# Reordering of the numerator and denominator recurrence scans, with their neighbouring stages, in the vector engine's per-chunk step

A Trainium2 kernel in raw Bass, reviewed for correctness before it was run.

## The reference

~~~python
import numpy as np
import jax
import jax.numpy as jnp
def _softmax(x, axis=-1):
    return jax.nn.softmax(x, axis=axis)
def _gelu(x):
    return jax.nn.gelu(x, approximate=True)
def _silu(x):
    return jax.nn.silu(x)
def _sigmoid(x):
    return jax.nn.sigmoid(x)
def _layernorm(x, axis=-1, eps=1e-05):
    m = jnp.mean(x, axis=axis, keepdims=True)
    v = jnp.var(x, axis=axis, keepdims=True)
    return (x - m) / jnp.sqrt(v + eps)
def _scatter_add(tgt, idx, src, axis=0):
    return tgt.at[idx].add(src)
def _segment_sum(src, seg, n):
    return jax.ops.segment_sum(src, seg, n)
kernel_name = 'mk_seq_postln_d1_jaxref_r8_7a7bdb'
def setup_inputs(seed: int=0):
    np.random.seed(seed)
    _w = jnp.asarray
    def _L0_attn_setup():
        import jax, jax.numpy as jnp
        import numpy as np
        import math
        N_EMBD = 128
        N_LAYER = 24
        LAYER_ID = 12
        B, T = (8, 256)
        def _init_params():
            C = N_EMBD
            ratio_0_to_1 = LAYER_ID / (N_LAYER - 1)
            ratio_1_to_almost0 = 1.0 - LAYER_ID / N_LAYER
            h = np.arange(C, dtype=np.float64)
            decay_speed = -5.0 + 8.0 * (h / (C - 1)) ** (0.7 + 1.3 * ratio_0_to_1)
            zigzag = ((np.arange(C) + 1) % 3 - 1) * 0.5
            time_first = np.ones(C) * math.log(0.3) + zigzag
            xline = (np.arange(C, dtype=np.float64) / C).reshape(1, 1, C)
            time_mix_k = xline ** ratio_1_to_almost0
            time_mix_v = xline ** ratio_1_to_almost0 + 0.3 * ratio_0_to_1
            time_mix_r = xline ** (0.5 * ratio_1_to_almost0)
            f32 = lambda a: jnp.asarray(a, dtype=jnp.float32)
            return (f32(decay_speed), f32(time_first), f32(time_mix_k), f32(time_mix_v), f32(time_mix_r))
        def _wkv(w, u, k, v):
            kT = jnp.swapaxes(k, 0, 1)
            vT = jnp.swapaxes(v, 0, 1)
            def step(carry, kv_t):
                p, q, o = carry
                kt, vt = kv_t
                no = jnp.maximum(o, u + kt)
                A = jnp.exp(o - no)
                Bc = jnp.exp(u + kt - no)
                y = (A * p + Bc * vt) / (A * q + Bc)
                no2 = jnp.maximum(w + o, kt)
                A2 = jnp.exp(w + o - no2)
                B2 = jnp.exp(kt - no2)
                return ((A2 * p + B2 * vt, A2 * q + B2, no2), y)
            z = jnp.zeros(k.shape[::2], dtype=k.dtype)
            init = (z, z, jnp.full_like(z, -1e+38))
            _, yT = jax.lax.scan(step, init, (kT, vT))
            return jnp.swapaxes(yT, 0, 1)
        key = jax.random.key(seed)
        kx, kk, kv, kr, ko = jax.random.split(key, 5)
        C = N_EMBD
        scale = 1.0 / np.sqrt(C)
        time_decay, time_first, tmk, tmv, tmr = _init_params()
        return {'x': jax.random.normal(kx, (B, T, C), dtype=jnp.float32), 'time_decay': time_decay, 'time_first': time_first, 'time_mix_k': tmk, 'time_mix_v': tmv, 'time_mix_r': tmr, 'W_key': jax.random.uniform(kk, (C, C), jnp.float32, -scale, scale), 'W_value': jax.random.uniform(kv, (C, C), jnp.float32, -scale, scale), 'W_receptance': jax.random.uniform(kr, (C, C), jnp.float32, -scale, scale), 'W_output': jax.random.uniform(ko, (C, C), jnp.float32, -scale, scale)}
    _L0_attn_in = _L0_attn_setup()
    def _L0_ffn_setup():
        import jax, jax.numpy as jnp
        import numpy as np
        D = 128
        F = 4 * D
        E = 8
        NS = 2
        TOP_K = 2
        B, S = (2, 128)
        key = jax.random.key(seed)
        ks = jax.random.split(key, 7)
        w = 1.0 / np.sqrt(D)
        wf = 1.0 / np.sqrt(F)
        return {'x': jax.random.normal(ks[0], (B, S, D), jnp.float32), 'centroids': jax.random.normal(ks[1], (E, D), jnp.float32) * w, 'routing_bias': jnp.zeros((E,), jnp.float32), 'Wfc_r': jax.random.normal(ks[2], (E, F, D), jnp.float32) * w, 'Wproj_r': jax.random.normal(ks[3], (E, D, F), jnp.float32) * wf, 'Wfc_sh': jax.random.normal(ks[4], (NS, F, D), jnp.float32) * w, 'Wproj_sh': jax.random.normal(ks[5], (NS, D, F), jnp.float32) * wf}
    _L0_ffn_in = _L0_ffn_setup()
    _d = {'L0_attn_x': _L0_attn_in['x'], 'L0_attn_time_decay': _L0_attn_in['time_decay'], 'L0_attn_time_first': _L0_attn_in['time_first'], 'L0_attn_time_mix_k': _L0_attn_in['time_mix_k'], 'L0_attn_time_mix_v': _L0_attn_in['time_mix_v'], 'L0_attn_time_mix_r': _L0_attn_in['time_mix_r'], 'L0_attn_W_key': _L0_attn_in['W_key'], 'L0_attn_W_value': _L0_attn_in['W_value'], 'L0_attn_W_receptance': _L0_attn_in['W_receptance'], 'L0_attn_W_output': _L0_attn_in['W_output'], 'L0_ffn_centroids': _L0_ffn_in['centroids'], 'L0_ffn_routing_bias': _L0_ffn_in['routing_bias'], 'L0_ffn_Wfc_r': _L0_ffn_in['Wfc_r'], 'L0_ffn_Wproj_r': _L0_ffn_in['Wproj_r'], 'L0_ffn_Wfc_sh': _L0_ffn_in['Wfc_sh'], 'L0_ffn_Wproj_sh': _L0_ffn_in['Wproj_sh']}
    _x0 = _d['L0_attn_x']
    _d['L0_attn_x'] = jax.random.normal(jax.random.fold_in(jax.random.key(seed), 1), (4, 1024, 128), dtype=_x0.dtype)
    del _x0
    return _d
def reference(L0_attn_x, L0_attn_time_decay, L0_attn_time_first, L0_attn_time_mix_k, L0_attn_time_mix_v, L0_attn_time_mix_r, L0_attn_W_key, L0_attn_W_value, L0_attn_W_receptance, L0_attn_W_output, L0_ffn_centroids, L0_ffn_routing_bias, L0_ffn_Wfc_r, L0_ffn_Wproj_r, L0_ffn_Wfc_sh, L0_ffn_Wproj_sh):
    def _L0_attn_ref(x, time_decay, time_first, time_mix_k, time_mix_v, time_mix_r, W_key, W_value, W_receptance, W_output):
        import jax, jax.numpy as jnp
        import numpy as np
        import math
        N_EMBD = 128
        N_LAYER = 24
        LAYER_ID = 12
        B, T = (8, 256)
        def _init_params():
            C = N_EMBD
            ratio_0_to_1 = LAYER_ID / (N_LAYER - 1)
            ratio_1_to_almost0 = 1.0 - LAYER_ID / N_LAYER
            h = np.arange(C, dtype=np.float64)
            decay_speed = -5.0 + 8.0 * (h / (C - 1)) ** (0.7 + 1.3 * ratio_0_to_1)
            zigzag = ((np.arange(C) + 1) % 3 - 1) * 0.5
            time_first = np.ones(C) * math.log(0.3) + zigzag
            xline = (np.arange(C, dtype=np.float64) / C).reshape(1, 1, C)
            time_mix_k = xline ** ratio_1_to_almost0
            time_mix_v = xline ** ratio_1_to_almost0 + 0.3 * ratio_0_to_1
            time_mix_r = xline ** (0.5 * ratio_1_to_almost0)
            f32 = lambda a: jnp.asarray(a, dtype=jnp.float32)
            return (f32(decay_speed), f32(time_first), f32(time_mix_k), f32(time_mix_v), f32(time_mix_r))
        def _wkv(w, u, k, v):
            kT = jnp.swapaxes(k, 0, 1)
            vT = jnp.swapaxes(v, 0, 1)
            def step(carry, kv_t):
                p, q, o = carry
                kt, vt = kv_t
                no = jnp.maximum(o, u + kt)
                A = jnp.exp(o - no)
                Bc = jnp.exp(u + kt - no)
                y = (A * p + Bc * vt) / (A * q + Bc)
                no2 = jnp.maximum(w + o, kt)
                A2 = jnp.exp(w + o - no2)
                B2 = jnp.exp(kt - no2)
                return ((A2 * p + B2 * vt, A2 * q + B2, no2), y)
            z = jnp.zeros(k.shape[::2], dtype=k.dtype)
            init = (z, z, jnp.full_like(z, -1e+38))
            _, yT = jax.lax.scan(step, init, (kT, vT))
            return jnp.swapaxes(yT, 0, 1)
        xx = jnp.concatenate([jnp.zeros_like(x[:, :1]), x[:, :-1]], axis=1)
        xk = x * time_mix_k + xx * (1.0 - time_mix_k)
        xv = x * time_mix_v + xx * (1.0 - time_mix_v)
        xr = x * time_mix_r + xx * (1.0 - time_mix_r)
        k = jnp.einsum('btc,dc->btd', xk, W_key)
        v = jnp.einsum('btc,dc->btd', xv, W_value)
        r = jnp.einsum('btc,dc->btd', xr, W_receptance)
        sr = jax.nn.sigmoid(r)
        w = -jnp.exp(time_decay)
        wkv = _wkv(w, time_first, k, v)
        return jnp.einsum('btc,dc->btd', sr * wkv, W_output)
    def _L0_ffn_ref(x, centroids, routing_bias, Wfc_r, Wproj_r, Wfc_sh, Wproj_sh):
        import jax, jax.numpy as jnp
        import numpy as np
        D = 128
        F = 4 * D
        E = 8
        NS = 2
        TOP_K = 2
        B, S = (2, 128)
        raw = jnp.einsum('bsd,ed->bse', x, centroids)
        routing_scores = jax.nn.sigmoid(raw)
        balanced = jax.nn.sigmoid(raw + routing_bias)
        _, top_idx = jax.lax.top_k(balanced, TOP_K)
        gathered = jnp.take_along_axis(routing_scores, top_idx, axis=-1)
        top_w = jax.nn.softmax(gathered, axis=-1)
        combine = jnp.sum(jax.nn.one_hot(top_idx, E, dtype=x.dtype) * top_w[..., None], axis=-2)
        h_sh = jax.nn.gelu(jnp.einsum('bsd,nfd->bsnf', x, Wfc_sh), approximate=False)
        shared_out = jnp.einsum('bsnf,ndf->bsd', h_sh, Wproj_sh)
        h_r = jax.nn.gelu(jnp.einsum('bsd,efd->bsef', x, Wfc_r), approximate=False)
        expert_out = jnp.einsum('bsef,edf->bsed', h_r, Wproj_r)
        routed_out = jnp.einsum('bsed,bse->bsd', expert_out, combine)
        return x + shared_out + routed_out
    x = L0_attn_x
    x = _layernorm(x + _L0_attn_ref(x, L0_attn_time_decay, L0_attn_time_first, L0_attn_time_mix_k, L0_attn_time_mix_v, L0_attn_time_mix_r, L0_attn_W_key, L0_attn_W_value, L0_attn_W_receptance, L0_attn_W_output), axis=-1)
    x = _layernorm(x + _L0_ffn_ref(x, L0_ffn_centroids, L0_ffn_routing_bias, L0_ffn_Wfc_r, L0_ffn_Wproj_r, L0_ffn_Wfc_sh, L0_ffn_Wproj_sh), axis=-1)
    return x
_drawn_inputs = setup_inputs
def setup_inputs(seed=0):
    import zlib
    import numpy as np
    out = dict(_drawn_inputs(seed))
    spreads = {'L0_ffn_routing_bias': (0.0, 0.1)}
    factors = {'L0_attn_time_first': 2.888, 'L0_attn_time_mix_k': 2.853, 'L0_attn_time_mix_r': 4.188}
    for name, (base, spread) in spreads.items():
        noise = np.random.default_rng([zlib.crc32(name.encode()), seed]).standard_normal(out[name].shape)
        drawn = base * np.exp(spread * noise) if base else spread * noise
        out[name] = jnp.asarray(drawn.astype(out[name].dtype))
    for name, factor in factors.items():
        out[name] = (out[name] * factor).astype(out[name].dtype)
    return out
~~~

## The kernel before

This version passed the check below.

Parts that the change does not touch are left out, as marked.

~~~python
from contextlib import ExitStack
import numpy as np
import concourse.bass as bass
from concourse import mybir
ALU = mybir.AluOpType
ACT = mybir.ActivationFunctionType
AX_X = mybir.AxisListType.X
F32 = mybir.dt.float32
F16 = mybir.dt.float16
I32 = mybir.dt.int32
U32 = mybir.dt.uint32
P = 128
B, T, C = 4, 1024, 128
TOKENS = B * T
CH = 512
TILES = CH // P
CHUNKS = TOKENS // CH
HALVES = T // CH
NT = TOKENS // P
E = 8
NS = 2
TOP_K = 2
FF = 512
FC = FF // P
SF = NS * FC
UT = 256
UH = UT // P
CAP = TOKENS + UT
ROW = 2 * C + 2
DUMP = E * CAP
UNITS = (TOP_K * TOKENS + E * (UT - 1)) // UT
RING = 4
BODY = 2 * RING
assert (UNITS + 1) % BODY == 0
EXPERT_BITS = E.bit_length() - 1
EPS = 1e-5
RSQRT_LINKS = 8
SW = 64.0
SX = 64.0
SH = 16.0
# ... lines 41 to 53 left out
FIRST_UNITS = [Unit(0, j) for j in range(1, BODY)]
LAST_UNIT = Unit((UNITS + 1) // BODY - 1, BODY - 1)
PASSES = (UNITS + 1) // BODY
LAST0, LAST1 = (Chunk(CHUNKS // 2 - 1, i) for i in range(2))
def build(nc, xT, w_att, vecs, w_sh, w_rt, cent, bias, kf, kh, kid, out):
    ctx = ExitStack()
    with ctx:
        def sb(name, shape, dt=F32):
            return ctx.enter_context(nc.sbuf_tensor(name, shape, dt))
        def sem(name):
            return ctx.enter_context(nc.semaphore(name))
        sorted_x = nc.dram_tensor("sorted_x", (DUMP + UT, ROW), F16, kind="Internal").ap()
        routed_y = nc.dram_tensor("routed_y", (TOKENS * TOP_K, C), F32, kind="Internal").ap()
# ... lines 67 to 177 left out
        ps = ctx.enter_context(nc.psum_tensor("ps", [P, 8, 512], F32))
        K, V, R, ATT = (ps[:, i, :] for i in range(4))
        HID = [hid[i // 2][:, i % 2 * CH:(i % 2 + 1) * CH] for i in range(4)]
        TR = ps[:, 4, :].bitcast(F16).rearrange("p (s n) -> p s n", s=2)
        FCB = [ps[:, 5 + i, :] for i in range(2)]
        Y = ps[:, 7, :]
        LOGIT = ps[:, 3, 0:TILES * E]
        RANK = ps[:, 2, 64:64 + TILES * E]
        TOTAL = ps[:, 2, 128:128 + E]
        FCU = [ps[:, 2 * i:2 * i + 2, :].rearrange("p b n -> p (b n)") for i in range(2)]
        TRU = [ps[:, 4 + i, 0:UT].bitcast(F16).rearrange("p (s n) -> p s n", s=2) for i in range(2)]
        YU = [ps[:, 6 + i, 0:UH * C] for i in range(2)]
# ... lines 190 to 293 left out
        def _(sp):
# ... lines 295 to 344 left out
            for n in range(CHUNKS):
                if n < CHUNKS - 2:
                    sp.wait_ge(fin_done, (n + 1) * TILES)
                elif n == CHUNKS - 2:
                    sp.wait_ge(fin_done, (n + 1) * TILES - 1)
                    sp.wait_ge(fin_last, 1)
# ... lines 351 to 644 left out
            def roots(n):
                act.wait_ge(f_var, n + 1)
                nc.scalar.activation(root[:, :], var_e[:, :], ACT.Sqrt).then_inc(f_root, 1)
            def finish(n, i):
                act.wait_ge(f_norm, n * 2 + 2)
                k = n * 2 + i
                if k >= 4:
                    act.wait_ge(stored[k % 4], k // 4 * 16)
                for t in range(TILES - 1 if k == CHUNKS - 2 else TILES):
                    j = i * TILES + t
                    nc.scalar.activation(fin[k % 4][:, t, :], total[n][:, j, :], ACT.Identity,
                                         bias=f_shift[n % 2][:, j:j + 1], scale=f_rstd[n % 2][:, j:j + 1]).then_inc(fin_done, 1)
            roots(0)
            for n in range(CHUNKS // 2):
                finish(n, 0)
                if n < CHUNKS // 2 - 1:
                    finish(n, 1)
                    roots(n + 1)
        @block.vector
        def _(dve):
            v = nc.vector
            def per_tile(x):
                return x.rearrange("p (t e) -> p t e", e=E)
            def scan_max(c):
                S = state[c.par]
                if c.par == 1:
                    dve.wait_ge(o_done, c.n)
                    v.tensor_copy(S[:, 0, 0:1], state[0][:, 0, CH:CH + 1]).then_inc(carried, 1)
                    dve.wait_ge(carried, c.half + 1)
                dve.wait_ge(k_ready, c.n + 1)
                v.tensor_tensor_scan(S[:, 0, 1:CH + 1], w_row[:, :], K, S[:, 0, 0:1], ALU.add, ALU.max).then_inc(o_done, 1)
                dve.wait_ge(o_done, c.n + 1)
                v.scalar_tensor_tensor(out=diff[:, 0, :], in0=S[:, 0, 0:CH], scalar=neg_w[:, 0:1], in1=K,
                                       op0=ALU.add, op1=ALU.subtract).then_inc(diff_done, 1)
                v.scalar_tensor_tensor(out=diff[:, 1, :], in0=K, scalar=vec[:, 1:2], in1=S[:, 0, 0:CH],
                                       op0=ALU.add, op1=ALU.subtract).then_inc(diff_done, 1)
            def values_state(c):
                dve.wait_ge(v_ready, c.n + 1)
                dve.wait_ge(exp_state, c.n + 1)
                v.tensor_tensor(b2v[:, :], V, expd[:, 0, 0, :], ALU.mult).then_inc(b2v_done, 1)
            def values_out(c):
                dve.wait_ge(exp_out, c.n + 1)
                v.tensor_tensor(bv[:, :], V, expd[:, 1, 1, :], ALU.mult).then_inc(bv_done, 1)
            def scan_p(c):
                S = state[c.par]
                if c.par == 1:
                    dve.wait_ge(q_done, c.n)
                    v.tensor_copy(S[:, 1:3, 0:1], state[0][:, 1:3, CH:CH + 1]).then_inc(sums_carried, 1)
                    dve.wait_ge(sums_carried, c.half + 1)
                dve.wait_ge(b2v_done, c.n + 1)
                v.tensor_tensor_scan(S[:, 1, 1:CH + 1], expd[:, 1, 0, :], b2v[:, :], S[:, 1, 0:1], ALU.mult, ALU.add).then_inc(p_done, 1)
            def scan_q(c):
                S = state[c.par]
                v.tensor_tensor_scan(S[:, 2, 1:CH + 1], expd[:, 1, 0, :], expd[:, 0, 0, :], S[:, 2, 0:1], ALU.mult, ALU.add).then_inc(q_done, 1)
            def old_part(c):
                dve.wait_ge(q_done, c.n + 1)
                v.tensor_tensor(aq[:, :], state[c.par][:, 2, 0:CH], expd[:, 0, 1, :], ALU.mult).then_inc(aq_done, 1)
            def denominators(c):
                dve.wait_ge(aq_done, c.n + 1)
                v.tensor_tensor(den[:, :], aq[:, :], expd[:, 1, 1, :], ALU.add).then_inc(den_done, 1)
            def join(c):
                dve.wait_ge(gate_done, c.n + 1)
                dve.wait_ge(den_done, c.n + 1)
                v.scalar_tensor_tensor(out=both[:, :], in0=exp_r[:, :], scalar=1.0, in1=den[:, :],
                                       op0=ALU.add, op1=ALU.mult).then_inc(both_done, 1)
            def gated_out(c, q):
                dve.wait_ge(both_done, c.n + 1)
                for i in range(2):
                    half = slice(i * CH // 2, (i + 1) * CH // 2)
                    v.reciprocal(inverse[:, half], both[:, half]).then_inc(inverse_done, 1)
                    if i == 0:
                        dve.wait_ge(num_done, c.n + 1)
                    elif q is not None:
                        choose_max(q)
                    dve.wait_ge(inverse_done, c.n * 2 + i + 1)
                    v.tensor_tensor(gated[:, half], num[:, half], inverse[:, half], ALU.mult).then_inc(gated_done, 1)
            def moments(n, w, eps, bst_s, mv_s, var_s):
                dve.wait_ge(bst_s, n * w + w)
                v.tensor_tensor(ln_d[:, 0:w], bst[:, 0:w, 1], bst[:, 0:w, 4], ALU.subtract).then_inc(mv_s, 1)
                v.tensor_tensor(ln_s[:, 0:w], bst[:, 0:w, 2], bst[:, 0:w, 5], ALU.add).then_inc(mv_s, 1)
                v.tensor_tensor(ln_m[:, 0:w], bst[:, 0:w, 1], bst[:, 0:w, 4], ALU.add).then_inc(mv_s, 1)
                dve.wait_ge(mv_s, n * 5 + 1)
                v.tensor_tensor(ln_q[:, 0:w], ln_d[:, 0:w], ln_d[:, 0:w], ALU.mult).then_inc(mv_s, 1)
                dve.wait_ge(mv_s, n * 5 + 2)
                v.tensor_scalar(ln_e[:, 0:w], ln_s[:, 0:w], 1.0 / C, eps, ALU.mult, ALU.add).then_inc(mv_s, 1)
                dve.wait_ge(mv_s, n * 5 + 5)
                v.scalar_tensor_tensor(out=var_e[:, 0:w], in0=ln_q[:, 0:w], scalar=0.25, in1=ln_e[:, 0:w],
                                       op0=ALU.mult, op1=ALU.add).then_inc(var_s, 1)
            def rsqrt(c, rs_s, norm_s, between):
                done = [0]
                def link(ins):
                    ins.then_inc(rs_s, 1)
                    if done[0] < len(between):
                        between[done[0]]()
                    done[0] += 1
                    dve.wait_ge(rs_s, c.n * RSQRT_LINKS + done[0])
                dve.wait_ge(var_done, c.n + 1)
                link(v.tensor_scalar(root[:, 0:TILES].bitcast(I32), var_e[:, 0:TILES].bitcast(I32), -0.5, float(0x5f3759df),
                                     ALU.mult, ALU.add))
                y, var, square, part = (x[:, 0:TILES] for x in (root, var_e, rs_a, rs_b))
                link(v.tensor_tensor(square, y, y, ALU.mult))
                link(v.scalar_tensor_tensor(out=part, in0=square, scalar=-0.5, in1=var, op0=ALU.mult, op1=ALU.mult))
                link(v.scalar_tensor_tensor(out=y, in0=part, scalar=1.5, in1=y, op0=ALU.add, op1=ALU.mult))
                link(v.tensor_tensor(square, y, y, ALU.mult))
                link(v.tensor_tensor(part, square, var, ALU.mult))
                link(v.tensor_scalar(square, part, 0.375, -1.25, ALU.mult, ALU.add))
                link(v.tensor_tensor(square, square, part, ALU.mult))
                last = v.scalar_tensor_tensor(out=rstd[:, 0:TILES], in0=square, scalar=1.875, in1=y, op0=ALU.add, op1=ALU.mult)
                last.then_inc(norm_s, 1)
                dve.wait_ge(norm_s, c.n * 2 + 1)
                v.scalar_tensor_tensor(out=shift[:, 0:TILES], in0=ln_m[:, 0:TILES], scalar=-0.5, in1=rstd[:, 0:TILES],
                                       op0=ALU.mult, op1=ALU.mult).then_inc(norm_s, 1)
            def norm_stats(c):
                dve.wait_ge(att_ready, c.n + 1)
                for t in range(TILES):
                    v.bn_stats(bst[:, t, :], ATT[:, t * P:(t + 1) * P]).then_inc(bst_done, 1)
                moments(c.n, TILES, EPS, bst_done, mv_done, var_done)
            def split_rows(c):
                for i in range(2):
                    half = slice(i * TILES // 2, (i + 1) * TILES // 2)
                    x = x1[c.par][:, half, :]
                    dve.wait_ge(x1_done, c.n * TILES + half.stop)
                    if i == 0 and not (isinstance(c.half, int) and c.half == 0):
                        dve.wait_ge(scattered[c.par], c.half * (TILES * TOP_K * 16))
                    v.tensor_scalar(rows[c.par][:, half, 0:C], x, SX, None, ALU.mult).then_inc(high_done, 1)
                    dve.wait_ge(high_done, c.n * 2 + i + 1)
                    v.scalar_tensor_tensor(out=rows[c.par][:, half, C:2 * C], in0=x, scalar=SX, in1=rows[c.par][:, half, 0:C],
                                           op0=ALU.mult, op1=ALU.subtract).then_inc(rows_done, 1)
            def take_logits(c):
                dve.wait_ge(logit_ready, c.n + 1)
                v.tensor_scalar(logits[:, 0, :], LOGIT, 1.0 / (SW * SX), None, ALU.mult).then_inc(logits_done, 1)
                v.scalar_tensor_tensor(out=logits[:, 1, :], in0=LOGIT, scalar=1.0 / (SW * SX), in1=bias_row[:, :],
                                       op0=ALU.mult, op1=ALU.add).then_inc(logits_done, 1)
            def choose(c):
                dve.wait_ge(expl_done, c.n + 1)
                v.tensor_scalar(exps_1[:, :, :], exps_l[:, :, :], 1.0, None, ALU.add).then_inc(exp1_done, 1)
                dve.wait_ge(exp1_done, c.n + 1)
                v.reciprocal(scores[:, :, :], exps_1[:, :, :]).then_inc(scores_done, 1)
                dve.wait_ge(scores_done, c.n + 1)
            def choose_max(c):
                for t in range(TILES):
                    v.max(top[:, t, :], scores[:, 1, t * E:(t + 1) * E]).then_inc(top_done, 1)
                dve.wait_ge(top_done, c.n * TILES + TILES)
            def choose_index(c):
                for t in range(TILES):
                    v.max_index(top_i[:, t, :], top[:, t, :], scores[:, 1, t * E:(t + 1) * E]).then_inc(topi_done, 1)
            def top_floats(c):
                dve.wait_ge(topi_done, c.n * TILES + TILES)
                v.tensor_copy(top_f[:, :, :].rearrange("p k t -> p t k"), top_i[:, :, 0:TOP_K]).then_inc(topf_done, 1)
            def one_hots(c):
                dve.wait_ge(topf_done, c.n + 1)
                for k in range(TOP_K):
                    v.tensor_tensor(per_tile(hot[:, k, :]), per_tile(iota8),
                                    top_f[:, k, :].unsqueeze(2).to_broadcast([P, TILES, E]), ALU.is_equal).then_inc(hot_done, 1)
            def either(c):
                dve.wait_ge(hot_done, c.n * 2 + 2)
                v.tensor_tensor(chosen[:, :], hot[:, 0, :], hot[:, 1, :], ALU.add).then_inc(chosen_done, 1)
            def gaps(c):
                v.tensor_tensor(hot_s[:, :, :], hot[:, :, :],
                                scores[:, 0:1, :].to_broadcast([P, TOP_K, TILES * E]), ALU.mult).then_inc(hots_done, 1)
                dve.wait_ge(hots_done, c.n + 1)
                v.tensor_reduce(got[:, :, :], hot_s[:, :, :].rearrange("p k (t e) -> p k t e", e=E), AX_X, ALU.add).then_inc(got_done, 1)
                dve.wait_ge(got_done, c.n + 1)
                v.tensor_tensor(gap[:, bass.ds(c.n * TILES, TILES)], got[:, 0, :], got[:, 1, :], ALU.subtract).then_inc(gap_done, 1)
            def slot_steps(c):
                def add_taken():
                    dve.wait_ge(rank_ready, c.n + 1)
                    if not (isinstance(c.n, int) and c.n == 0):
                        dve.wait_ge(taken_done, c.n)
                    v.tensor_tensor(per_tile(slot_e[:, :]), per_tile(RANK), taken[:, :].unsqueeze(1).to_broadcast([P, TILES, E]),
                                    ALU.add).then_inc(slote_done, 1)
                def take():
                    dve.wait_ge(slote_done, c.n + 1)
                    v.tensor_tensor(taken[:, :], TOTAL, taken[:, :], ALU.add).then_inc(taken_done, 1)
                def pick():
                    v.tensor_tensor(hot_r[:, :, :], hot[:, :, :],
                                    slot_e[:, :].unsqueeze(1).to_broadcast([P, TOP_K, TILES * E]), ALU.mult).then_inc(hotr_done, 1)
                def reduce():
                    dve.wait_ge(hotr_done, c.n + 1)
                    v.tensor_reduce(slot_f[:, :, :], hot_r[:, :, :].rearrange("p k (t e) -> p k t e", e=E), AX_X, ALU.add).then_inc(slotf_done, 1)
                def to_int():
                    dve.wait_ge(slotf_done, c.n + 1)
                    v.tensor_copy(slot[c.par][:, :, :], slot_f[:, :, :]).then_inc(slot_done, 1)
                return [add_taken, take, pick, reduce, to_int]
            def add_shared(c):
                dve.wait_ge(proj_done, c.n * SF + SF)
                v.scalar_tensor_tensor(out=base[:, bass.ds(c.n * TILES, TILES), :], in0=Y.rearrange("p (t d) -> p t d", d=C),
                                       scalar=0.5, in1=x1[c.par][:, :, :],
                                       op0=ALU.mult, op1=ALU.add).then_inc(base_done, 1)
            def step(c, q, n):
                if n is not None and q is not None:
                    dve.wait_ge(relu_done, n.n * 2)
                    scan_max(n)
                if c is not None:
                    values_state(c)
                if c is not None and q is not None:
                    values_out(c)
                if q is not None:
                    take_logits(q)
                if c is not None:
                    scan_p(c)
                if q is not None:
                    choose(q)
                if c is not None:
                    scan_q(c)
                if c is not None and q is None:
                    values_out(c)
                if q is not None and c is None:
                    choose_max(q)
                if c is not None:
                    old_part(c)
                    denominators(c)
                    join(c)
                    gated_out(c, q)
                if q is not None:
                    choose_index(q)
                    top_floats(q)
                    one_hots(q)
                    either(q)
                if n is not None and q is None:
                    scan_max(n)
                steps = slot_steps(q) if q is not None else []
                if c is not None:
                    norm_stats(c)
                    rsqrt(c, rs_step, norm_done, steps)
                else:
                    for s in steps:
                        s()
                if q is None:
                    low_shared()
                if q is not None:
                    gaps(q)
                if c is not None:
                    split_rows(c)
                if q is not None and c is None:
                    units_table()
                if q is not None:
                    add_shared(q)
            def low_shared():
                v.scalar_tensor_tensor(out=sh_w[:, 1, :], in0=sh_raw[:, 0, :], scalar=SW, in1=sh_w[:, 0, :],
                                       op0=ALU.mult, op1=ALU.subtract).then_inc(prep, 1)
            def units_table():
                tab = [0]
                def link(ins):
                    ins.then_inc(table, 1)
                    tab[0] += 1
                    dve.wait_ge(table, tab[0])
                dve.wait_ge(taken_done, CHUNKS)
                v.tensor_copy(end_row[:, :], taken[:, :]).then_inc(ends_ready, 1)
                dve.wait_ge(scattered[0], CHUNKS // 2 * (TILES * TOP_K * 16))
                v.tensor_copy(rows[0][:, :, 0:2 * C], rows[1][:, :, 0:2 * C]).then_inc(copy_done, 1)
                link(v.tensor_tensor(cnt_f[:, :], taken[:, :], consts[:, K_EN:K_EN + E], ALU.add))
                link(v.tensor_copy(cnt_i[:, :], cnt_f[:, :]))
                link(v.tensor_scalar(tile_i[:, :], cnt_i[:, :], UT.bit_length() - 1, None, ALU.logical_shift_right))
                link(v.tensor_copy(tile_f[:, :], tile_i[:, :]))
                link(v.tensor_tensor_scan(cum[:, :], ones8[:, :], tile_f[:, :], 0.0, ALU.mult, ALU.add))
                cum_b = cum[:, :].unsqueeze(1).to_broadcast([P, UNITS, E])
                link(v.tensor_tensor(past[:, :, :], iota_u.unsqueeze(2).to_broadcast([P, UNITS, E]), cum_b, ALU.is_ge))
                link(v.tensor_reduce(unit_e[:, :], past[:, :, :], AX_X, ALU.add))
                link(v.tensor_tensor(past_c[:, :, :], past[:, :, :], cum_b, ALU.mult))
                link(v.tensor_reduce(unit_s[:, :], past_c[:, :, :], AX_X, ALU.max))
                link(v.tensor_tensor(unit_j[:, :], iota_u, unit_s[:, :], ALU.subtract))
                link(v.tensor_scalar(unit_r[:, :], unit_e[:, :], float(CAP), None, ALU.mult))
                link(v.scalar_tensor_tensor(out=unit_r2[:, :], in0=unit_j[:, :], scalar=float(UT), in1=unit_r[:, :],
                                            op0=ALU.mult, op1=ALU.add))
                link(v.tensor_scalar(unit_row[:, :], unit_r2[:, :], float(DUMP), None, ALU.min))
                link(v.memset(unit_w[:, UNITS:UNITS + 2 * RING], 0.0))
                link(v.tensor_scalar(unit_w[:, 0:UNITS], unit_e[:, :], float(E - 1), None, ALU.min))
                link(v.scalar_tensor_tensor(out=code2[:, :], in0=unit_w[:, 1:UNITS + 2 * RING - 1], scalar=float(E),
                                            in1=unit_w[:, 0:UNITS + 2 * RING - 2], op0=ALU.mult, op1=ALU.add))
                link(v.scalar_tensor_tensor(out=code4[:, :], in0=code2[:, 2:UNITS + RING + 2], scalar=float(E ** 2),
                                            in1=code2[:, 0:UNITS + RING], op0=ALU.mult, op1=ALU.add))
                link(v.scalar_tensor_tensor(out=codes[:, :, 0], in0=unit_w[:, RING:UNITS + RING], scalar=float(E ** RING),
                                            in1=code4[:, 0:UNITS], op0=ALU.mult, op1=ALU.add))
                v.scalar_tensor_tensor(out=codes[:, :, 1], in0=unit_w[:, 2 * RING:UNITS + 2 * RING], scalar=float(E ** RING),
                                       in1=code4[:, RING:UNITS + RING], op0=ALU.mult, op1=ALU.add).then_inc(table_ready, 1)
            count = [0]
            def counted(ins):
                ins.then_inc(prep, 1)
                count[0] += 1
            counted(v.memset(w_row[:, :], 0.0))
            counted(v.memset(state[0][:, 0, 0:1], -1e38))
            counted(v.memset(state[0][:, 1:3, 0:1], 0.0))
            counted(v.memset(ones8[:, :], 1.0))
            dve.wait_ge(att_in, 32)
            counted(v.tensor_scalar(one_minus[:, :], vec[:, 2:5], -1.0, 1.0, ALU.mult, ALU.add))
            dve.wait_ge(prep, count[0])
            for i in range(3):
                counted(v.tensor_scalar(att_w[:, i, 0, :], att_raw[:, i, :], vec[:, 2 + i:3 + i], None, ALU.mult))
                counted(v.tensor_scalar(att_w[:, i, 1, :], att_raw[:, i, :], one_minus[:, i:i + 1], None, ALU.mult))
                if i == 0:
                    assert count[0] == PREP_K
            assert count[0] == PREP_MIX
            dve.wait_ge(decay_done, 1)
            counted(v.tensor_scalar(neg_w[:, :], decay[:, :], -1.0, None, ALU.mult))
            dve.wait_ge(prep, count[0])
            counted(v.tensor_scalar(w_row[:, :], w_row[:, :], neg_w[:, 0:1], None, ALU.add))
            dve.wait_ge(prep, count[0])
            scan_max(Chunk(0, 0))
            dve.wait_ge(consts_in, 48)
            dve.wait_ge(shared_in, 48)
            counted(v.tensor_copy(taken[:, :], consts[:, K_EB:K_EB + E]))
            counted(v.tensor_scalar(cent_w[:, 0, :], cent_raw[:, :], SW, None, ALU.mult))
            counted(v.tensor_scalar(sh_w[:, 0, :], sh_raw[:, 0, :], SW, None, ALU.mult))
            dve.wait_ge(prep, count[0])
            counted(v.scalar_tensor_tensor(out=cent_w[:, 1, :], in0=cent_raw[:, :], scalar=SW, in1=cent_w[:, 0, :],
                                           op0=ALU.mult, op1=ALU.subtract))
            assert count[0] == PREP_ALL - 1, count[0]
            step(Chunk(0, 0), None, Chunk(0, 1))
            step(Chunk(0, 1), Chunk(0, 0), Chunk(1, 0))
            with dve.Fori(1, CHUNKS // 2 - 1) as h:
                step(Chunk(h, 0), Chunk(h - 1, 1), Chunk(h, 1))
                step(Chunk(h, 1), Chunk(h, 0), Chunk(h + 1, 0))
            step(LAST0, Chunk(CHUNKS // 2 - 2, 1), LAST1)
            step(LAST1, LAST0, None)
            step(None, LAST1, None)
            dve.wait_ge(gapt_done, 1)
            v.tensor_scalar(gap_1[:, :], gap_e[:, :], 1.0, None, ALU.add).then_inc(mix_step, 1)
            dve.wait_ge(mix_step, 1)
            v.reciprocal(gap_r[:, :], gap_1[:, :]).then_inc(mix_step, 1)
            dve.wait_ge(mix_step, 2)
            v.tensor_scalar(mix[:, 0, :], gap_r[:, :], 0.5, None, ALU.mult).then_inc(mix_done, 1)
            v.tensor_scalar(mix[:, 1, :], gap_r[:, :], -0.5, 0.5, ALU.mult, ALU.add).then_inc(mix_done, 1)
            def unit_split(u):
                b = u.buf % 2
                for h in range(2):
                    part = slice(h * 2 * UT, (h + 1) * 2 * UT)
                    dve.wait_ge(u_hid, u.n * 2 + 1 + h)
                    if h == 0 and not (isinstance(u.n, int) and u.n < 2):
                        dve.wait_ge(u_y, u.n - 1)
                    v.tensor_scalar(hid_h[b][:, part], hid[b][:, part], SH, None, ALU.mult).then_inc(u_hidh, 1)
                    dve.wait_ge(u_hidh, u.n * 2 + 1 + h)
                    v.scalar_tensor_tensor(out=hid_l[b][:, part], in0=hid[b][:, part], scalar=SH, in1=hid_h[b][:, part],
                                           op0=ALU.mult, op1=ALU.subtract).then_inc(u_hidl, 1)
            for u in FIRST_UNITS:
                unit_split(u)
            with dve.Fori(1, PASSES) as g:
                for j in range(BODY):
                    unit_split(Unit(g, j))
            def first_result(t):
                v.scalar_tensor_tensor(out=acc[0][:, t, :], in0=yl[:, t, 0:C], scalar=mix[:, 0, t:t + 1], in1=base[:, t, :],
                                       op0=ALU.mult, op1=ALU.add).then_inc(acc_0, 1)
            def second_result(k, t):
                j = k * TILES + t
                v.scalar_tensor_tensor(out=total[k // 2][:, k % 2 * TILES + t, :], in0=yl[:, j, C:2 * C], scalar=mix[:, 1, j:j + 1],
                                       in1=acc[k % 4][:, t, :], op0=ALU.mult, op1=ALU.add).then_inc(total_done, 1)
            def chunk_stats(k):
                dve.wait_ge(total_done, (k + 1) * TILES)
                for t in range(TILES):
                    j = k % 2 * TILES + t
                    v.bn_stats(bst[:, j, :], total[k // 2][:, j, :]).then_inc(f_bst, 1)
            def norm_steps(n):
                def guess():
                    dve.wait_ge(f_root, n + 1)
                    v.reciprocal(rs_y[:, :], root[:, :]).then_inc(f_rs, 1)
                def half_square():
                    dve.wait_ge(f_rs, n * 3 + 1)
                    v.scalar_tensor_tensor(out=rs_a[:, :], in0=rs_y[:, :], scalar=-0.5, in1=rs_y[:, :],
                                           op0=ALU.mult, op1=ALU.mult).then_inc(f_rs, 1)
                def times_var():
                    dve.wait_ge(f_rs, n * 3 + 2)
                    v.tensor_tensor(rs_b[:, :], rs_a[:, :], var_e[:, :], ALU.mult).then_inc(f_rs, 1)
                def newton():
                    dve.wait_ge(f_rs, n * 3 + 3)
                    if n > 1:
                        dve.wait_ge(fin_done, (n - 1) * 2 * TILES)
                    v.scalar_tensor_tensor(out=f_rstd[n % 2][:, :], in0=rs_b[:, :], scalar=1.5, in1=rs_y[:, :],
                                           op0=ALU.add, op1=ALU.mult).then_inc(f_norm, 1)
                def shifts():
                    dve.wait_ge(f_norm, n * 2 + 1)
                    v.scalar_tensor_tensor(out=f_shift[n % 2][:, :], in0=ln_m[:, :], scalar=-0.5, in1=f_rstd[n % 2][:, :],
                                           op0=ALU.mult, op1=ALU.mult).then_inc(f_norm, 1)
                return [guess, half_square, times_var, newton, shifts]
            dve.wait_ge(mix_done, 2)
            dve.wait_ge(yl_in[0], 16)
            for t in range(TILES):
                first_result(t)
            for n in range(CHUNKS // 2):
                steps = norm_steps(n - 1) if n > 0 else []
                for k in (2 * n, 2 * n + 1):
                    if k == 0:
                        dve.wait_ge(acc_0, TILES)
                    else:
                        dve.wait_ge(acc_done, k)
                    for t in range(TILES):
                        second_result(k, t)
                        if k % 2 == 0 and t < len(steps):
                            steps[t]()
                    if k % 2 == 0:
                        for step_left in steps[TILES:]:
                            step_left()
                    chunk_stats(k)
                moments(n, 2 * TILES, EPS / 4, f_bst, f_mv, f_var)
            n = CHUNKS // 2 - 1
            for last_step in norm_steps(n):
                last_step()
            dve.wait_ge(f_norm, n * 2 + 2)
            for i in range(2):
                dve.wait_ge(stored[2 + i], 16)
            for j in range(TILES - 1, 2 * TILES):
                k = n * 2 + j // TILES
                v.tensor_scalar(fin[k % 4][:, j % TILES, :], total[n][:, j, :], f_rstd[n % 2][:, j:j + 1], f_shift[n % 2][:, j:j + 1],
                                ALU.mult, ALU.add).then_inc(fin_last, 1)
        @block.gpsimd
        def _(pool):
            g_ = nc.gpsimd
            def hold_wait(i):
                g_.tensor_tensor(waiter[:, i, :], no_ids[:, :], no_ids[:, :], ALU.add)
            def numerator_a(c):
                pool.wait_ge(p_done, c.n + 1)
                pool.wait_ge(exp_out, c.n + 1)
                g_.tensor_tensor(ap_[:, :], expd[:, 0, 1, :], state[c.par][:, 1, 0:CH], ALU.mult).then_inc(ap_done, 1)
            def numerator_b(c):
                pool.wait_ge(ap_done, c.n + 1)
                pool.wait_ge(bv_done, c.n + 1)
# ... lines 1060 to 1066 left out
            def result_rows(c, k, src):
                if k == 0:
                    pool.wait_ge(rows_done, c.n * 2 + 2)
                    pool.wait_ge(slot_done, c.n + 1)
                    if not (isinstance(c.half, int) and c.half == 0):
                        pool.wait_ge(scattered[c.par], c.half * (TILES * TOP_K * 16))
                elif src == c.par:
                    pool.wait_ge(scattered[c.par], c.half * (TILES * TOP_K * 16) + TILES * 16)
                else:
# ... lines 1076 to 1144 left out
PREP_K, PREP_MIX, PREP_ALL = 7, 11, 18
def kernel(**inputs):
# ... lines 1147 to 1167 left out
    kf[:, K_I8:K_I8 + TILES * E] = _np.tile(_np.arange(E), TILES)
# ... lines 1169 to 1176 left out
    for name, arr in dict(xT=xT, w_att=w_att, vecs=vecs, w_sh=w_sh, w_rt=w_rt, cent=cent, bias=bias, kf=kf, kh=kh, kid=kid).items():
        arr = _np.ascontiguousarray(arr)
        arrays[f"in_{name}"] = arr
        args.append(nc.dram_tensor(f"in_{name}", arr.shape, _mybir.dt.from_np(arr.dtype), kind="ExternalInput").ap())
    args.append(nc.dram_tensor("out_0", (B, T, C), _mybir.dt.float32, kind="ExternalOutput").ap())
# ... lines 1182 to 1185 left out
~~~

## The change

The step now runs the denominator recurrence (`scan_q`) straight after the logits are taken, and the numerator recurrence (`scan_p`) after the router's `choose`. The denominator state, which feeds `old_part`, `denominators` and `join`, is thus ready early, with router work between the two scans. The separate `if c is not None` blocks are folded into one, with `choose_max` as the `elif` for the final router-only step. The arithmetic and the number of instructions are meant to stay the same.

~~~diff
--- before.py
+++ after.py
@@ -841,22 +841,21 @@
                     values_out(c)
                 if q is not None:
                     take_logits(q)
                 if c is not None:
-                    scan_p(c)
+                    scan_q(c)
                 if q is not None:
                     choose(q)
                 if c is not None:
-                    scan_q(c)
-                if c is not None and q is None:
-                    values_out(c)
-                if q is not None and c is None:
-                    choose_max(q)
-                if c is not None:
+                    scan_p(c)
+                    if q is None:
+                        values_out(c)
                     old_part(c)
                     denominators(c)
                     join(c)
                     gated_out(c, q)
+                elif q is not None:
+                    choose_max(q)
                 if q is not None:
                     choose_index(q)
                     top_floats(q)
                     one_hots(q)
~~~

## The check

The check is the build for the chip, then a run in the instruction-level simulator with its race detector on. The run must end, and the outputs must be finite and agree with the reference within bounds. The ways it can end:

A. it passes
B. a data race: two accesses to the same memory (SBUF, PSUM or DRAM) that nothing orders, a PSUM bank conflict among them
C. a semaphore race: a wait that different increments can meet, or an increment or clear that is not ordered with a wait and can change what the wait sees
D. deadlock or hang: instructions wait on each other for ever, whether the build finds the cycle, the simulator stops, or the run times out
E. NaN or inf turns up in an output or on the way
F. wrong values: finite, but they differ from the reference by more than the check allows
G. a read of memory that was never written or still holds another tile's data, or an access out of bounds
H. the build refuses the kernel: no space, an operand or instruction that the hardware rules do not allow, or a check of the builder such as low-precision accumulation
I. the chip stops the program with an error

## The review, before the run

**Carry of p and q into the second chunk of a sequence (riskiest).** Each batch row has 1024 tokens in two chunks. Chunk par 0 uses `state[0]` and chunk par 1 uses `state[1]`. The carry for both sums sits inside `scan_p`, under `if c.par == 1`: `v.tensor_copy(S[:, 1:3, 0:1], state[0][:, 1:3, CH:CH + 1])`. The slice `1:3` covers p (row 1) and q (row 2). `scan_q` has no carry of its own. It takes its initial value from `S[:, 2, 0:1]` and relied on `scan_p` having run first.

- `step(Chunk(0,0), None, Chunk(0,1))`: `scan_q` reads `state[0][:, 2, 0:1]`, set by `counted(v.memset(state[0][:, 1:3, 0:1], 0.0))`. This is fine.
- `step(Chunk(0,1), Chunk(0,0), Chunk(1,0))`: `scan_q` now reads `state[1][:, 2, 0:1]` before the copy. The vector engine's preamble memsets only `state[0]`, and no visible line writes that column except the carry. The simulator holds NaN there.
- The scan computes `A2*q + B2` from a NaN initial value, so all 512 columns of `state[1][:, 2, 1:CH+1]` become NaN. `old_part` reads columns 0..511. Column 0 is right by then, because the copy has run, but columns 1..511 are NaN. They pass through `aq`, `den`, `both`, `inverse` and `gated` into the attention output, the logits and the expert choice.
- Later odd chunks would start from the q carried for the previous batch row, which is also wrong. On memory that happened to be finite, the result would be wrong values.

No wait can repair this, since the producer now follows its consumer in the same instruction stream.

**Copy after the scan (write after read on `S[:, 2, 0:1]`).** Every par 1 step has a `q`, so `choose(q)` lies between, with waits on `exp1_done` and `scores_done` from later vector instructions. The old read has finished before the copy.

**p carry.** `dve.wait_ge(q_done, c.n)` used to imply that the previous `scan_p` had finished, and no longer does. The previous `gated_out` waits `num_done`. The Pool numerator behind it waits `ap_done`, and `numerator_a` waits `p_done`. So `state[0][:, 1, CH]` is still ordered.

**`expd` reuse (second doubt).** `scan_p` is now the last vector reader of `expd[:, 1, 0, :]`. The ScalarE wait before the next chunk's exponentials is not shown. If it waits on `q_done`, it can now overwrite that row while `scan_p` reads it, because `scan_max(n)` has already produced the next `diff` at the top of the step. That window opens at chunk 1, after its `scan_q` has already read the unwritten column. In the first step `scan_max(n)` comes after `gated_out`, so it is closed there.

**Inputs of the moved `scan_q`.** `values_state` waits `exp_state >= c.n + 1` before it, which covers `expd[:, 1, 0, :]` and `expd[:, 0, 0, :]`. It does not read `b2v`.

**Counts.** `p_done` and `q_done` rise once per chunk as before, and `sums_carried` once per odd chunk. `scan_p` waits `q_done >= c.n`, already passed when `q_done` is `c.n + 1`. `old_part` waits `q_done >= c.n + 1`, also met. No cycle is formed.

**Other moves.** `values_out` with `q is None` still precedes `denominators`. `choose_max` in the `elif` runs exactly when `c is None` and `q` exists, as before. With both present it still runs inside `gated_out`.

**Build.** No shapes, dtypes, operands or allocations change.

The place that deserves the least trust is `scan_q(c)` ahead of the carry in `scan_p(c)`, first at `Chunk(0, 1)`. The unwritten word shows itself as NaN out of the scan.

Chances: A 2%, B 14%, C 1%, D 2%, E 56%, F 5%, G 18%, H 1%, I 1%.

Forecast: E

## The result

The version read memory that it had not written, or went out of bounds.

~~~text
RuntimeError: Attempt to read data for sbuf tensor state1 (id: 27) accessed memory that's uninitialized
~~~

## The repair

A later version passed the same check. Against the failing version:

~~~diff
--- before.py
+++ after.py
@@ -681,26 +681,27 @@
             def values_state(c):
                 dve.wait_ge(v_ready, c.n + 1)
                 dve.wait_ge(exp_state, c.n + 1)
                 v.tensor_tensor(b2v[:, :], V, expd[:, 0, 0, :], ALU.mult).then_inc(b2v_done, 1)
             def values_out(c):
                 dve.wait_ge(exp_out, c.n + 1)
                 v.tensor_tensor(bv[:, :], V, expd[:, 1, 1, :], ALU.mult).then_inc(bv_done, 1)
             def scan_p(c):
                 S = state[c.par]
-                if c.par == 1:
-                    dve.wait_ge(q_done, c.n)
-                    v.tensor_copy(S[:, 1:3, 0:1], state[0][:, 1:3, CH:CH + 1]).then_inc(sums_carried, 1)
-                    dve.wait_ge(sums_carried, c.half + 1)
                 dve.wait_ge(b2v_done, c.n + 1)
                 v.tensor_tensor_scan(S[:, 1, 1:CH + 1], expd[:, 1, 0, :], b2v[:, :], S[:, 1, 0:1], ALU.mult, ALU.add).then_inc(p_done, 1)
             def scan_q(c):
                 S = state[c.par]
+                if c.par == 1:
+                    dve.wait_ge(q_done, c.n)
+                    dve.wait_ge(p_done, c.n)
+                    v.tensor_copy(S[:, 1:3, 0:1], state[0][:, 1:3, CH:CH + 1]).then_inc(sums_carried, 1)
+                    dve.wait_ge(sums_carried, c.half + 1)
                 v.tensor_tensor_scan(S[:, 2, 1:CH + 1], expd[:, 1, 0, :], expd[:, 0, 0, :], S[:, 2, 0:1], ALU.mult, ALU.add).then_inc(q_done, 1)
             def old_part(c):
                 dve.wait_ge(q_done, c.n + 1)
                 v.tensor_tensor(aq[:, :], state[c.par][:, 2, 0:CH], expd[:, 0, 1, :], ALU.mult).then_inc(aq_done, 1)
             def denominators(c):
                 dve.wait_ge(aq_done, c.n + 1)
                 v.tensor_tensor(den[:, :], aq[:, :], expd[:, 1, 1, :], ALU.add).then_inc(den_done, 1)
             def join(c):
                 dve.wait_ge(gate_done, c.n + 1)
~~~

## Which parts matter

Each of these was run through the same check:

- only the part of the repair at lines 690 to 693 (from `if c.par == 1:`) of the failing version: read memory that it had not written, or went out of bounds, as before
- only the part of the repair at lines 698 to 698 (from `v.tensor_tensor_scan(S[:, 2, 1:CH + 1], expd[:, 1, 0, :], expd[:, 0, 0`) of the failing version: failed with a data race ("RaceCondition: Single-core race (core 0) / READ(state1) without proper synchronization with prior op WRITE(state1) which is DVE instruction #72, but this READ is only synchronized with DVE instructions through #71. / Prior Instruction I-4672 : DVE TensorCopy wait:S[q_done]>=1 out=[dt.float32@state1_set+513:[[1539, 128], [513, 2]]] in=[dt.float32@state0_set+1025:[[1539, 128], [513, 2]]]  update:S[sums_carried]++1")

## Why

**The fault.** The two running sums are carried from `state[0]` to `state[1]` by one copy. In the failing version that copy sits inside `scan_p`, under `if c.par == 1`: `v.tensor_copy(S[:, 1:3, 0:1], state[0][:, 1:3, CH:CH + 1])`. The slice `1:3` covers row 1 (p) and row 2 (q). `scan_q` has no carry of its own and takes its start from `S[:, 2, 0:1]`. The change calls `scan_q(c)` before `scan_p(c)`, so on odd chunks the consumer precedes its producer in one instruction stream.

**Order of events.**
- `step(Chunk(0, 0), None, Chunk(0, 1))` works on `state[0]`. Its column 0 was set by `counted(v.memset(state[0][:, 1:3, 0:1], 0.0))`.
- In the same step `scan_max` for `Chunk(0, 1)` copies only row 0 into `state[1]`.
- `step(Chunk(0, 1), Chunk(0, 0), Chunk(1, 0))` then issues `scan_q` with `S = state[1]`. No printed instruction has written `state[1][:, 2, 0:1]` by then.

The simulator refuses that read and names `state1`. The message names no instruction. By the printed order this scan is the first reader of rows 1 and 2 of `state[1]`, because `numerator_a` on Pool waits for `p_done` of the same chunk.

**The repair.** It has two parts, and the part runs show that neither is enough.
- Removing the carry from `scan_p` alone leaves no visible carry of p and q. The run fails as before.
- Adding the carry to `scan_q` alone removes the uninitialised read, and the run reaches a data race. Both functions now copy. For `Chunk(0, 1)`, `c.half` is 0, so each copy is followed by `dve.wait_ge(sums_carried, c.half + 1)`, a wait for 1. The first copy raises the semaphore to 1. The wait after the second copy is already met, so it does not hold `scan_p` until that copy has landed.

The race text fits the second copy. Its output starts at element 513 with step 513 and count 2, which is column 0 of rows 1 and 2 in rows of 513. Its wait is `S[q_done]>=1`. The reader is not printed; by code order the next one is `scan_p`, through `S[:, 1, 0:1]`. The Trainium skill's page "VectorE: DVE Perf Modes" says that the flush between two vector instructions does not make a same-engine read after a write safe, and lists a semaphore among the things that removed the stale read.

Together the two parts put one copy ahead of both scans, with one increment per odd chunk. `c.half + 1` is then an exact count again. This cures the fault: the carried q is in place before it is read.

**Not settled.** The added `dve.wait_ge(p_done, c.n)` matches the new order, since `q_done` no longer implies that the previous `scan_p` has finished. The chain through `num_done` and `ap_done` may already order the two, and the repair without this line was not run. The folded `if` blocks and the `elif` for `choose_max` stay in the passing version, so they did not cause the failure. The order q before p stays too: it failed with the carry inside `scan_p` and passes with the carry ahead of both scans.

## On a chip

Yes by the code, though no chip run is shown: the denominator scan of the first odd chunk would start from whatever bytes lie in `state[1][:, 2, 0:1]`. Each later odd chunk would start from the q carried for the previous batch row, which is finite but wrong, and nothing in the code would report it.

## The review in hindsight

The review found the cause and its place: "The slice `1:3` covers p (row 1) and q (row 2). `scan_q` has no carry of its own", and it named `Chunk(0, 1)` as the first case. The step that decided it was listing every visible writer of `state[1][:, 2, 0:1]` and finding only the copy that now comes later.

It chose another letter. "The unwritten word shows itself as NaN out of the scan" assumed that the simulator would carry out the read and pass NaN on. The tool stopped at the read itself, which is case G, given 18% against 56% for E. Once the argument rested on a read with no earlier write, the read was the first event that could fail.

The second doubt, the reuse of `expd[:, 1, 0, :]`, was kept open because the ScalarE wait is not shown. The passing version keeps `scan_q` before `scan_p` and changes nothing there, so the check does not support that doubt.

## What to carry to other kernels

When stages are reordered, look inside each helper for work it does on another's behalf: here a copy in `scan_p` also set the start value of `scan_q`. For the operand that a moved instruction reads, find the earlier write on the first trip that uses each buffer, not only on the buffer that the preamble sets. When a carry is moved, take it out of its old place in the same edit: two copies with one semaphore count let the second copy's wait be met by the first. A read of a never-written word can stop the simulator at the read, before any NaN reaches an output.
